# A change to a kernel

A Trainium2 kernel in raw Bass. Each change is traced through the code before it is run; then its result is given, and at the end why.

## The inputs

From the reference program:

~~~python
kernel_name = 'mk_flamingo_gated_d1_seqx_r4_c39f7c'
~~~

The reference program's inputs, by name, type and shape:

~~~text
x: float32 [16, 112, 256]
ctx_1024: float32 [16, 375, 256]
g_xattn: float32 [1]
g_ffn: float32 [1]
L0_xattn_Wq: float32 [256, 1024]
L0_xattn_Wkv: float32 [256, 2048]
L0_xattn_Wo: float32 [1024, 256]
L0_xattn_ln1_w: float32 [256]
L0_xattn_ln1_b: float32 [256]
L0_xattn_ln2_w: float32 [256]
L0_xattn_ln2_b: float32 [256]
L0_ffn_gate_w: float32 [4, 256]
L0_ffn_eg: float32 [4, 688, 256]
L0_ffn_eu: float32 [4, 688, 256]
L0_ffn_ed: float32 [4, 256, 688]
L0_ffn_sg: float32 [688, 256]
L0_ffn_su: float32 [688, 256]
L0_ffn_sd: float32 [256, 688]
~~~

## The kernel

This version passes the check below. Parts that the changes do not touch are left out, as marked.

~~~python
from contextlib import ExitStack
import concourse.bass as bass
from concourse import mybir
ALU = mybir.AluOpType
ACT = mybir.ActivationFunctionType
AX = mybir.AxisListType
F32 = mybir.dt.float32
F32R = mybir.dt.float32r
EPS = 1e-5
P = 128
DH = 64
KT = 4
CT = 3
PAIRS = 8
GB = 4
def flamingo_block(nc, x, ctx_in, g_xattn, g_ffn, Wq, Wkv, Wo, ln_wb,
                   gate_wT, gateT, upT, downT, out):
    B, L, D = x.shape
    S = ctx_in.shape[1]
    INNER = Wq.shape[1]
    E1, _, I = gateT.shape
    E = E1 - 1
    C = D // P
    SK = S + L
    KW = (SK + KT - 1) // KT * KT
    KR = KW // KT
    SR = S // CT
    H = INNER // DH
    assert H == 2 * PAIRS and S % CT == 0 and KW - SK == 1 and C == 2
    N = B * L
    GT = GB * L
    G = B // GB
    MS = [116] * 4 + [112] * 2
# ... lines 34 to 38 left out
    SPLIT = lambda t: t.bitcast(F32)
    with ExitStack() as life:
        def sem(name):
            return life.enter_context(nc.semaphore(name))
        def sb(stack, name, shape, dt=F32):
            return stack.enter_context(nc.sbuf_tensor(name, shape, dt))
# ... lines 45 to 49 left out
        neghalf = sb(life, "neghalf", [P, CT])
# ... lines 51 to 57 left out
        one = ExitStack()
        wkv_h = sb(one, "wkv_h", [P, C, 2 * INNER], F32R)
        wkv_l = sb(one, "wkv_l", [P, C, 2 * INNER], F32R)
        wq = sb(one, "wq", [P, C, INNER])
        lnw = sb(one, "lnw", [P, 4, C])
        ctx_raw = sb(one, "ctx_raw", [SR, CT, D])
        rows = sb(one, "rows", [SR, CT + 1, D])
        st = sb(one, "st", [SR, CT + 1, 6])
        mv = sb(one, "mv", [SR, CT + 1, 2])
        ve = sb(one, "ve", [SR, CT + 1])
        rstd = sb(one, "rstd", [SR, CT + 1])
        lst = sb(one, "lst", [L, 6])
        lmv = sb(one, "lmv", [L, 2])
        lve = sb(one, "lve", [L, 1])
        lrstd = sb(one, "lrstd", [L, 1])
        val = sb(one, "val", [P, C, KW])
# ... lines 74 to 84 stand in the diff
        rsum = sb(one, "rsum", [L, H])
        rinv = sb(one, "rinv", [L, H])
        prob = sb(one, "prob", [L, 4, KW])
        probT = sb(one, "probT", [KR, 4, KT, L])
        o_h = sb(one, "o_h", [P, PAIRS, L], F32R)
        o_l = sb(one, "o_l", [P, PAIRS, L], F32R)
        one.close()
# ... lines 92 to 118 left out
        bank = [life.enter_context(nc.psum_tensor(f"bank{i}", [P, 512], F32)) for i in range(8)]
        bS = bank[0:2]
        bT = bank[2:4]
        bK, bV, bO, bM = bank[4:8]
        gb, ub, yb = bank[0:2], bank[4:6], [bank[6], bank[2]]
        rb = [bank[3], bank[7]]
        x_in, ctx_loaded, small_in, wq_in, out_done = map(sem, (
            "x_in", "ctx_loaded", "small_in", "wq_in", "out_done"))
        wk_in, wv_in, wo_in = map(sem, ("wk_in", "wv_in", "wo_in"))
# ... lines 128 to 143 stand in the diff
            "fstats", "faggr", "fve_done", "frstd_done", "frow_done", "ft_done", "xnT_done"))
        xn_hi_done, xn_lo_done, gated = map(sem, ("xn_hi_done", "xn_lo_done", "gated"))
        route, route_exp, comb_t, comb_c, comb_out = map(sem, (
            "route", "route_exp", "comb_t", "comb_c", "comb_out"))
        cb_in = [sem(f"cb_in{i}") for i in range(2)]
        ffw_in, ffw_hi, ffw_lo, gw_in = map(sem, ("ffw_in", "ffw_hi", "ffw_lo", "gw_in"))
        gate_mm, up_mm, silu_done, h_mul, h_hi_done, h_lo_done, down_mm, y_out, acc_done = map(sem, (
            "gate_mm", "up_mm", "silu_done", "h_mul", "h_hi_done", "h_lo_done", "down_mm", "y_out",
            "acc_done"))
# ... lines 153 to 159 stand in the diff
        W0 = 1
        F0 = 1
        H0 = 2
        D0 = 1
        Y0 = 1
        A0 = 1
        ROUTED = 12
        def piece(g):
            return (P, bass.ds(g * I, I)), (MS[0], bass.ds(g * D + GUW, D))
        LAST = ((MS[4], slice(GUW + 4 * D, FW)),)
# ... lines 170 to 183 stand in the diff
            load_ctx(0)
            sp.dma_start(x1[:, :, :], x.rearrange("b l d -> l b d")).then_inc(x_in, 16)
            sp.dma_start(lnw[:, :, :], ln_wb).then_inc(small_in, 16)
            sp.dma_start(gates[:, 0:1], g_xattn.rearrange("(a n) -> a n", a=1).broadcast_to((P, 1))
                         ).then_inc(small_in, 16)
            sp.dma_start(gates[:, 1:2], g_ffn.rearrange("(a n) -> a n", a=1).broadcast_to((P, 1))
                         ).then_inc(small_in, 16)
            for c in range(C):
                sp.dma_start(raw[:, c * INNER:(c + 1) * INNER],
                             Wkv[c * P:(c + 1) * P, 0:INNER]).then_inc(wk_in, 16)
            sp.dma_start(wq[:, :, :], Wq.rearrange("(c p) n -> p c n", p=P)).then_inc(wq_in, 16)
            for c in range(C):
                sp.dma_start(raw[:, (C + c) * INNER:(C + c + 1) * INNER],
                             Wkv[c * P:(c + 1) * P, INNER:2 * INNER]).then_inc(wv_in, 16)
            load_ctx(1)
            sp.wait_ge(wk_lo, C)
            sp.dma_start(raw[:, 0:PAIRS * D].rearrange("p (j d) -> p j d", j=PAIRS),
                         Wo.rearrange("(j p) d -> p j d", p=P)).then_inc(wo_in, 16)
            with sp.Fori(2, B) as t:
                load_ctx(t)
            def load_expert(k):
                gate = gateT[k, :, :].rearrange("(c p) i -> p c i", p=P)
                up = upT[k, :, :].rearrange("(c p) i -> p c i", p=P)
                for n, w in enumerate((gate, up)):
                    sp.dma_start(raw[:, n * C * I:(n + 1) * C * I].rearrange("p (c i) -> p c i", c=C),
                                 w).then_inc(ffw_in, 16)
                for m0, m1 in ((0, 4), (4, M6)):
                    sp.dma_start(
# ... lines 212 to 214 left out
            def load_comb(k):
                sp.dma_start(cb[k % 2][:, :],
                             comb_dram[(k - 1) * B:k * B, :].rearrange("b l -> (b l)")
                             .partition_broadcast(P)).then_inc(cb_in[k % 2], 16)
            sp.wait_ge(wv_lo, C)
            sp.wait_ge(wo_lo, 1)
            load_expert(0)
            sp.wait_ge(x1_done, X0 + B)
            sp.dma_start(gw[:, :, :], gate_wT.rearrange("(c p) e -> p c e", p=P)
                         ).then_inc(gw_in, 16)
            sp.wait_ge(ffw_lo, PIECES)
            load_expert(1)
            sp.wait_ge(comb_c, 1)
            sp.dma_start(comb_dram, combT[:, :]).then_inc(comb_out, 16)
            sp.wait_ge(comb_out, 16)
            sp.wait_ge(xn_lo_done, G)
            load_comb(1)
            load_comb(2)
            for k in range(2, E1):
                sp.wait_ge(ffw_lo, PIECES * k)
                load_expert(k)
                if k >= 3:
                    sp.wait_ge(y_out, Y0 + C * G * (k - 1))
                    load_comb(k)
            QB = B // 4
            for q in range(4):
                sp.wait_ge(fin, QB * (q + 1))
                sp.dma_start(out[q * QB:(q + 1) * QB, :, :].rearrange("b l d -> l b d"),
                             x1[:, q * QB:(q + 1) * QB, :]).then_inc(out_done, 16)
            sp.wait_ge(out_done, 64)
        @block.tensor
        def _(pe):
            def three(out_ap, w_hi, w_lo, m_hi, m_lo, start, stop):
                pe.matmul(out_ap, w_hi, m_hi, start=start, stop=False)
                pe.matmul(out_ap, w_hi, m_lo, start=False, stop=False)
                return pe.matmul(out_ap, w_lo, m_hi, start=False, stop=stop)
            def turn_rows(t, c, bank_free):
                pe.wait_ge(rows_done, t + 1)
                for s, at_least in bank_free:
                    pe.wait_ge(s, at_least)
                for r in range(CT + 1):
                    n = SR if r < CT else L
                    mm = pe.transpose(bM[:, r * SR:r * SR + n], rows[0:n, r, c * P:(c + 1) * P],
                                      ident[0:n, 0:n])
                mm.then_inc(kvt_done, 1)
            def project_q(t, half, bank_free):
                pe.wait_ge(xq_done, t + 1)
                for s, at_least in bank_free:
                    pe.wait_ge(s, at_least)
                for i in range(4):
                    j = 4 * half + i
                    for c in range(C):
                        mm = pe.matmul(bM[:, i * L:(i + 1) * L], wq[:, c, j * P:(j + 1) * P],
                                       xq[:, c, :], start=(c == 0), stop=(c == C - 1))
                mm.then_inc(qproj, 1)
            def project_k(t, j):
                if j == 0:
# ... lines 272 to 281 stand in the diff
            def project_v(t, i, half):
                last = (i, half) == (PAIRS // 2 - 1, 1)
# ... lines 284 to 290 stand in the diff
                        s = 2 * half + n
                        cols = slice(INNER + 2 * P * i, INNER + 2 * P * (i + 1))
                        keys = slice(s * KR, (s + 1) * KR)
                        mm = three(to[0:KR, n * 2 * P:(n + 1) * 2 * P], kv_h[:, c, keys],
                                   kv_l[:, c, keys], wkv_h[:, c, cols], wkv_l[:, c, cols],
                                   c == 0, c == C - 1)
# ... lines 297 to 320 stand in the diff
                    pe.wait_ge(o_lo_done, O0 + 2 * b + j // 4)
                for s in range(KT):
                    for u in range(2):
                        mm = pe.matmul(bO[DH * u:DH * (u + 1), (j % 4) * L:(j % 4 + 1) * L],
                                       v[:, s, P * j + DH * u:P * j + DH * (u + 1)],
                                       probT[:, (2 * j + u) % 4, s, :],
                                       start=(s == 0), stop=(s == KT - 1))
                mm.then_inc(pv_done, 1)
            def project_out(b, bank_free):
                pe.wait_ge(o_lo_done, O0 + 2 * b + 2)
                for s, at_least in bank_free:
                    pe.wait_ge(s, at_least)
                for j in range(PAIRS):
# ... lines 334 to 341 stand in the diff
                mm.then_inc(ft_done, 1)
            def batch(b, before, next1, next2):
                for j in range(PAIRS):
                    if j > 0:
                        scores(b, j)
                        turn(b, j - 1)
                    if next1:
                        project_k(b + 1, j)
                        if j >= 2:
# ... lines 351 to 367 stand in the diff
                    project_v(b + 1, 3, 1)
# ... lines 369 to 375 stand in the diff
            pe.wait_ge(wq_in, 16)
            project_q(0, 0, [(val_done, 2)])
            pe.wait_ge(wk_lo, C)
# ... lines 379 to 389 stand in the diff
            for i in range(PAIRS // 2):
                project_v(0, i, 0)
                project_v(0, i, 1)
            pe.wait_ge(wo_lo, 1)
            batch(0, False, True, True)
            with pe.Fori(1, B - 2) as b:
                batch(b, True, True, True)
            batch(B - 2, True, True, False)
            batch(B - 1, True, False, False)
            def hidden(k, wt, g, m):
                n = (k * G + g) * M6 + m
                pe.wait_ge(h_mul, n + 1)
                if m == 0:
                    pe.wait_ge(ffw_lo, PIECES * k + PIECES - 1)
                    if isinstance(k, int):
                        pe.wait_ge(xn_lo_done, g + 1)
                for part, to, done in ((0, gb, gate_mm), (1, ub, up_mm)):
                    for c in range(C):
                        cols = slice((C * part + c) * I + MO[m], (C * part + c) * I + MO[m] + MS[m])
                        tok = bass.ds(g * GT, GT)
                        mm = three(to[m % 2][0:MS[m], 0:GT], w_h[wt][:, cols], w_l[wt][:, cols],
                                   xn_h[:, c, tok], xn_l[:, c, tok], c == 0, c == C - 1)
                    mm.then_inc(done, 1)
            def down(k, wt, g, m):
# ... lines 414 to 419 left out
                for c in range(C):
                    cols = slice(GUW + m * D + c * P, GUW + m * D + (c + 1) * P)
                    mm = three(yb[c][:, 0:GT], w_h[wt][0:MS[m], cols], w_l[wt][0:MS[m], cols],
                               h_h[0:MS[m], m, :], h_l[0:MS[m], m, :], m == 0, m == M6 - 1)
                mm.then_inc(down_mm, 1)
            def group(k, wt, g):
                for m in range(M6):
                    hidden(k, wt, g, m)
                    if 1 <= m < M6 - 2:
                        down(k, wt, g, m - 1)
                for m in range(M6 - 3, M6):
                    down(k, wt, g, m)
            def expert(k, wt):
                with pe.Fori(0, G) as g:
# ... lines 434 to 440 stand in the diff
                for c in range(C):
                    mm = pe.matmul(bank[3][0:L, b * E:(b + 1) * E], xnT[:, c, b * L:(b + 1) * L],
                                   gw[:, c, :], start=(c == 0), stop=(c == C - 1))
            mm.then_inc(gated, 1)
            with pe.Fori(G // 2, G) as g:
                group(0, 0, g)
            pe.wait_ge(route, ROUTED)
            pe.transpose(bM[0:E * B, 0:L], comb[:, :, :].rearrange("l e b -> l (e b)"),
# ... lines 449 to 452 left out
            for b in range(B):
# ... lines 454 to 457 left out
                for c in range(C):
                    mm = pe.transpose(rb[u][0:L, c * P:(c + 1) * P],
                                      accT[:, c, b * L:(b + 1) * L], ident[:, :])
                mm.then_inc(yt_done, 1)
        @block.scalar
        def _(act):
            def split_w(dst, src, loaded, at_least, done):
                act.wait_ge(loaded, at_least)
                act.activation(dst, src, ACT.Copy).then_inc(done, 1)
            def values_in(t, c):
                act.wait_ge(kvt_done, 2 * t + c + 1)
                if not (isinstance(t, int) and t == 0):
                    act.wait_ge(kv_hi_done, t)
                    act.wait_ge(kv_lo_done, t)
                    act.wait_ge(xq_done, t)
                act.activation(val[:, c, 0:S], bM[:, 0:S], ACT.Identity,
                               bias=lnw[:, 1, c:c + 1], scale=lnw[:, 0, c:c + 1])
                act.activation(val[:, c, S:SK], bM[:, S:SK], ACT.Identity,
                               bias=lnw[:, 3, c:c + 1], scale=lnw[:, 2, c:c + 1]
# ... lines 477 to 483 stand in the diff
                    act.wait_ge(pv_done, V0 + PAIRS * (t - 1) + 2 * i + 2)
                src = bK if (i, half) == (PAIRS // 2 - 1, 1) else bV
                act.activation(v[:, 2 * half:2 * half + 2, 2 * P * i:2 * P * (i + 1)],
                               src[0:KR, :].rearrange("p (s n) -> p s n", s=2), ACT.Copy
# ... lines 488 to 498 stand in the diff
                    act.activation(prob[:, h % 4, 0:SK], bS[u][0:L, 0:SK], ACT.Exp,
                                   bias=nmax[:, h:h + 1], accum_out=rsum[:, h:h + 1]
                                   ).then_inc(exped, 1)
            def heads_hi(b, half):
                act.wait_ge(pv_done, V0 + PAIRS * b + 4 * half + 4)
                act.wait_ge(wo_done, W0 + b)
                act.activation(o_h[:, 4 * half:4 * half + 4, :],
                               bO[:, 0:4 * L].rearrange("p (j l) -> p j l", j=4), ACT.Copy
                               ).then_inc(o_hi_done, 1)
            def residual_out(b):
                act.wait_ge(ft_done, F0 + b + 1)
                act.activation(xnT[:, :, bass.ds(b * L, L)],
                               bM[:, 0:C * L].rearrange("p (c l) -> p c l", c=C), ACT.Copy
                               ).then_inc(xnT_done, 1)
            def weights_hi(wt, parts):
                for n, cols in parts:
                    i = act.activation(w_h[wt][0:n, cols], raw[0:n, cols], ACT.Copy)
                i.then_inc(ffw_hi, 1)
# ... lines 517 to 524 stand in the diff
                            act.wait_ge(ffw_in, 64)
                            act.wait_ge(vproj, PAIRS * B)
                            act.wait_ge(qproj, 2 * B)
                        weights_hi(0, piece(j - 1) if j < PIECES else LAST)
                    if next1:
                        keys_hi(b + 1, j)
                        if j >= 2:
                            values_out(b + 1, (j - 2) // 2, j % 2)
                        if j == 4:
                            queries_hi(b + 1, 0)
                    if j == 4:
                        heads_hi(b, 0)
                    if next2 and j >= 5 and j < 7:
# ... lines 538 to 543 stand in the diff
                    values_out(b + 1, 3, 1)
                    exps(b + 1, 0)
            act.wait_ge(small_in, 48)
            act.wait_ge(const_set, 4)
            act.activation(tgate[:, :], gates[:, :], ACT.Tanh).then_inc(tanh_done, 1)
            for c in range(C):
                split_w(wkv_h[:, c, 0:INNER], raw[:, c * INNER:(c + 1) * INNER],
# ... lines 551 to 553 left out
            for c in range(C):
                split_w(wkv_h[:, c, INNER:2 * INNER], raw[:, (C + c) * INNER:(C + c + 1) * INNER],
                        wv_in, 16 * C, wv_hi)
            queries_hi(0, 0)
            for j in range(PAIRS):
# ... lines 559 to 561 left out
                if j == 1:
                    exps(0, 0)
# ... lines 564 to 577 left out
            def group(k, wt, g):
# ... lines 579 to 588 left out
                if k == 0:
                    act.wait_ge(down_mm, D0 + (k * G + g + 1) * M6)
                    for c in range(C):
                        act.activation(accT[:, c, bass.ds(g * GT, GT)], yb[c][:, 0:GT],
                                       ACT.Copy).then_inc(y_out, 1)
# ... lines 594 to 605 left out
            act.wait_ge(x1_done, X0 + B)
# ... lines 607 to 611 left out
            act.activation(ex[:, :, :], lg[:, :, :], ACT.Exp).then_inc(route_exp, 1)
            for g in range(G // 2 + 1, G):
                group(0, 0, g)
            weights_hi(1, LAST)
            expert(1, 1)
            expert(2, 0)
            expert(3, 1)
# ... lines 619 to 630 stand in the diff
                for n, r in TILES:
                    i = dve.bn_aggr(mv[0:n, r, :], st[0:n, r, :])
                i.then_inc(aggr, 1)
                dve.wait_ge(aggr, t + 1)
# ... lines 635 to 650 stand in the diff
                plain(dve)
                dve.bn_aggr(lmv[:, :], lst[:, :]).then_inc(laggr, 1)
                dve.wait_ge(laggr, t + 1)
                dve.tensor_scalar(lve[:, :], lmv[:, 1:2], EPS, None, ALU.add
                                  ).then_inc(lvar_eps, 1)
            def latent_norm(t):
                dve.wait_ge(lrstd_done, t + 1)
                dve.tensor_scalar(rows[0:L, CT, :], rows[0:L, CT, :], lmv[:, 0:1], lrstd[:, 0:1],
                                  ALU.subtract, ALU.mult).then_inc(rows_done, 1)
            def split_lo(dst, full, hi, waits, done):
                for s, at_least in waits:
                    dve.wait_ge(s, at_least)
                dve.tensor_tensor(dst, full, SPLIT(hi), ALU.subtract).then_inc(done, 1)
            def values_in_hi(t):
                dve.wait_ge(val_done, 2 * t + 2)
                if not (isinstance(t, int) and t == 0):
# ... lines 667 to 681 stand in the diff
                    dve.wait_ge(scored, H * b + h + 1)
                    dve.tensor_reduce(nmax[:, h:h + 1], bS[u][0:L, 0:SK], AX.X, ALU.max,
                                      negate=True).then_inc(maxed, 1)
# ... lines 685 to 696 stand in the diff
                         o_h[:, js, :], [(o_hi_done, 2 * b + half + 1)], o_lo_done)
            def rows_of(b):
                return x1[:, bass.ds(b, 1), :].rearrange("p a d -> p (a d)")
            def residual(b):
                dve.wait_ge(wo_done, W0 + b + 1)
                dve.scalar_tensor_tensor(rows_of(b), bM[0:L, 0:D], tgate[0:L, 0:1], rows_of(b),
                                         ALU.mult, ALU.add).then_inc(x1_done, 1)
            def residual_stats(b):
                dve.wait_ge(x1_done, X0 + b + 1)
# ... lines 706 to 712 left out
            def residual_norm(b):
                dve.wait_ge(frstd_done, b + 1)
                dve.wait_ge(ft_done, F0 + b)
                dve.tensor_scalar(frow[:, :], rows_of(b), fmv[:, 0:1], frstd[:, 0:1],
                                  ALU.subtract, ALU.mult).then_inc(frow_done, 1)
            def tokens_hi(g):
                tok = slice(g * GT, (g + 1) * GT)
                dve.tensor_copy(xn_h[:, :, tok], xnT[:, :, tok]).then_inc(xn_hi_done, 1)
            def batch(b, before, next1, next2):
# ... lines 722 to 729 stand in the diff
                        keys_lo(b + 1, j)
                        if j == 4:
                            queries_lo(b + 1, 0)
                    if j == 4:
                        heads_lo(b, 0)
                    if before and j == 0:
                        residual_stats(b - 1)
# ... lines 737 to 752 stand in the diff
                    dve.wait_ge(xnT_done, GB)
                    tokens_hi(0)
                if next2:
                    values_in_hi(b + 2)
                if next1:
                    maxima(b + 1, 0)
                    invert(b + 1, 0)
                    invert(b + 1, 1)
# ... lines 761 to 767 stand in the diff
                         wkv_h[:, c, 0:INNER], [(wk_hi, c + 1)], wk_lo)
            values_in_hi(0)
            queries_lo(0, 0)
            for j in range(PAIRS):
                keys_lo(0, j)
                if j == 0:
                    queries_lo(0, 1)
                    row_stats(1)
                if j == 1:
# ... lines 777 to 783 stand in the diff
            batch(0, False, True, True)
            with dve.Fori(1, B - 2) as b:
                batch(b, True, True, True)
            batch(B - 2, True, True, False)
            batch(B - 1, True, False, False)
            residual_stats(B - 1)
            dve.wait_ge(xnT_done, (G - 1) * GB)
# ... lines 791 to 806 left out
            def route_step(n):
# ... lines 808 to 812 left out
                if n == 1:
                    i = dve.tensor_tensor(lg[:, :, :], scores, over_e(lmax[:, :]), ALU.subtract)
# ... lines 815 to 819 left out
                if n == 4:
                    i = dve.tensor_tensor(sc[:, :, :], ex[:, :, :], over_e(wsum[:, :]), ALU.mult)
# ... lines 822 to 827 left out
                if n == 7:
                    i = dve.scalar_tensor_tensor(wsel[:, :, :], rank[:, :, :], 1.5, sc[:, :, :],
                                                 ALU.is_lt, ALU.mult)
# ... lines 831 to 836 left out
                if n == 11:
                    i = dve.tensor_tensor(comb[:, :, :].rearrange("p e b -> p b e"),
                                          wsel[:, :, :], over_e(wsum[:, :]), ALU.mult)
                i.then_inc(route, 1)
            def group(k, wt, g, steps=()):
                for m in range(M6):
# ... lines 843 to 846 left out
                    dve.tensor_tensor(hf[0:MS[m], m % 2, :], ub[m % 2][0:MS[m], 0:GT],
                                      sl[0:MS[m], m % 2, :], ALU.mult).then_inc(h_mul, 1)
# ... lines 849 to 852 left out
                    split_lo(h_l[0:MS[m], m, :], hf[0:MS[m], m % 2, :], h_h[0:MS[m], m, :],
# ... lines 854 to 856 left out
            def weighted(k, wt, g):
                dve.wait_ge(down_mm, D0 + (k * G + g + 1) * M6)
                dve.wait_ge(acc_done, A0 + C * ((k - 1) * G + g))
                for c in range(C):
                    dve.tensor_tensor(ytmp[:, c, :], yb[c][:, 0:GT],
                                      cb[wt][:, bass.ds(g * GT, GT)], ALU.mult
# ... lines 863 to 871 left out
            dve.wait_ge(xnT_done, B)
# ... lines 873 to 876 left out
            dve.tensor_copy(combT[:, :], bM[0:E * B, 0:L]).then_inc(comb_c, 1)
# ... lines 878 to 880 left out
            with dve.Fori(0, B // 2) as i:
                for u in range(2):
                    b = 2 * i + u
                    dve.wait_ge(yt_done, b + 1)
                    dve.scalar_tensor_tensor(rows_of(b), rb[u][0:L, 0:D], tgate[0:L, 1:2],
                                             rows_of(b), ALU.mult, ALU.add).then_inc(fin, 1)
        @block.gpsimd
        def _(pool):
            pool.memset(ident[:, :], 0.0).then_inc(ident0, 1)
            pool.memset(neghalf[:, :], -0.5).then_inc(const_set, 1)
            pool.memset(val[:, :, SK:KW], 0.0).then_inc(const_set, 1)
            pool.memset(prob[:, :, SK:KW], 0.0).then_inc(const_set, 1)
            pool.wait_ge(ident0, 1)
# ... lines 894 to 900 stand in the diff
                pool.sem_inc(s, start)
            pool.wait_ge(const_set, 4)
            def power(dst, src, cols):
                return pool.tensor_tensor(dst, src, cols, ALU.pow)
            def row_rstd(t):
                pool.wait_ge(var_eps, t + 1)
                power(rstd[:, 0:CT], ve[:, 0:CT], neghalf[0:SR, 0:CT])
                power(rstd[0:L, CT:CT + 1], ve[0:L, CT:CT + 1], neghalf[0:L, 0:1]
                      ).then_inc(rstd_done, 1)
# ... lines 910 to 912 left out
            def normalise(b, j):
                for u in range(2):
                    h = 2 * j + u
                    pool.wait_ge(inverted, H * b + h + 1)
                    plain(pool)
                    pool.tensor_scalar(prob[:, h % 4, 0:SK], prob[:, h % 4, 0:SK],
                                       rinv[:, h:h + 1], 1.0, ALU.mult, ALU.mult
                                       ).then_inc(normed, 1)
            def queries_in(t):
                pool.wait_ge(val_done, 2 * t + 2)
                if not (isinstance(t, int) and t == 0):
# ... lines 924 to 926 left out
            def values_in_lo(t):
                pool.wait_ge(kv_hi_done, t + 1)
                pool.tensor_tensor(kv_l[:, :, :], val[:, :, :], SPLIT(kv_h[:, :, :]),
                                   ALU.subtract).then_inc(kv_lo_done, 1)
# ... lines 931 to 933 left out
            def weights_lo(wt, count, parts):
                pool.wait_ge(ffw_hi, count)
                for n, cols in parts:
                    i = pool.tensor_tensor(w_l[wt][0:n, cols], raw[0:n, cols],
                                           SPLIT(w_h[wt][0:n, cols]), ALU.subtract)
                i.then_inc(ffw_lo, 1)
            def tokens_lo(g):
                tok = slice(g * GT, (g + 1) * GT)
                pool.wait_ge(xn_hi_done, g + 1)
                pool.tensor_tensor(xn_l[:, :, tok], xnT[:, :, tok], SPLIT(xn_h[:, :, tok]),
                                   ALU.subtract).then_inc(xn_lo_done, 1)
            def batch(b, before, next1, next2):
                for j in range(PAIRS):
                    if before and j == 1:
# ... lines 948 to 950 left out
                    if not next1 and 1 <= j <= PIECES:
# ... lines 952 to 959 left out
                if next1:
# ... lines 961 to 965 left out
            for c in range(C):
                pool.wait_ge(wv_hi, c + 1)
                pool.tensor_tensor(wkv_l[:, c, INNER:2 * INNER],
                                   raw[:, (C + c) * INNER:(C + c + 1) * INNER],
                                   SPLIT(wkv_h[:, c, INNER:2 * INNER]), ALU.subtract
# ... lines 971 to 977 left out
            pool.tensor_tensor(wo_l[:, :, :], raw[:, 0:PAIRS * D].rearrange("p (j d) -> p j d", j=PAIRS),
                               SPLIT(wo_h[:, :, :]), ALU.subtract).then_inc(wo_lo, 1)
# ... lines 980 to 1015 left out
        both = np.concatenate([np.asarray(shared)[None], np.asarray(routed)])
# ... lines 1017 to 1037 left out
~~~

## The check

Each version is built for the chip and then run in the instruction-level simulator with its race detector on. The run must end, and the outputs must be finite and agree with the reference within bounds. A version can fail by a data race, a semaphore race, a deadlock, NaN or inf, wrong values, a read of memory that it has not written, or a refusal by the build. The simulator fills memory that was never written with NaN and refuses most reads of bytes that still belong to an earlier tile.

## Change 1, to the kernel above

~~~diff
--- before.py
+++ after.py
@@ -74,11 +74,10 @@
         kv_h = sb(one, "kv_h", [P, C, KW], F32R)
         kv_l = sb(one, "kv_l", [P, C, KW], F32R)
         xq = sb(one, "xq", [P, C, L])
-        k_h = sb(one, "k_h", [P, PAIRS, KW], F32R)
-        k_l = sb(one, "k_l", [P, PAIRS, KW], F32R)
+        keys = sb(one, "keys", [P, PAIRS, 2, KW], F32R)
         wo_h = sb(one, "wo_h", [P, PAIRS, D], F32R)
         wo_l = sb(one, "wo_l", [P, PAIRS, D], F32R)
-        q_h = sb(one, "q_h", [P, PAIRS, L], F32R)
+        q_h = sb(one, "q_h", [P, PAIRS, 2, L], F32R)
         q_l = sb(one, "q_l", [P, PAIRS, L], F32R)
         v = sb(one, "v", [KR, KT, INNER])
         nmax = sb(one, "nmax", [L, H])
@@ -128,16 +127,17 @@
         wk_hi, wk_lo, wv_hi, wv_lo, wo_hi, wo_lo = map(sem, (
             "wk_hi", "wk_lo", "wv_hi", "wv_lo", "wo_hi", "wo_lo"))
         ident0, const_set, tanh_done = map(sem, ("ident0", "const_set", "tanh_done"))
-        stats, aggr, var_eps, rstd_done, lat_done = map(sem, (
-            "stats", "aggr", "var_eps", "rstd_done", "lat_done"))
+        stats, aggr, var_eps, rstd_done, lat_done, ctx_norm = map(sem, (
+            "stats", "aggr", "var_eps", "rstd_done", "lat_done", "ctx_norm"))
         lstats, laggr, lvar_eps, lrstd_done, rows_done = map(sem, (
             "lstats", "laggr", "lvar_eps", "lrstd_done", "rows_done"))
         kvt_done, val_done, kv_hi_done, kv_lo_done, xq_done = map(sem, (
             "kvt_done", "val_done", "kv_hi_done", "kv_lo_done", "xq_done"))
         kproj, k_hi_done, k_lo_done, vproj, v_out, qproj, q_hi_done, q_lo_done = map(sem, (
             "kproj", "k_hi_done", "k_lo_done", "vproj", "v_out", "qproj", "q_hi_done", "q_lo_done"))
-        scored, maxed, exped, inverted, normed, turned, turned_out = map(sem, (
-            "scored", "maxed", "exped", "inverted", "normed", "turned", "turned_out"))
+        scored, maxed, exped, inverted, normed, turned, q_dup_done = map(sem, (
+            "scored", "maxed", "exped", "inverted", "normed", "turned", "q_dup_done"))
+        turned_out = [sem(f"turned_out{u}") for u in range(2)]
         pv_done, o_hi_done, o_lo_done, wo_done, x1_done = map(sem, (
             "pv_done", "o_hi_done", "o_lo_done", "wo_done", "x1_done"))
         fstats, faggr, fve_done, frstd_done, frow_done, ft_done, xnT_done = map(sem, (
@@ -153,7 +153,7 @@
         yt_done, fin, waited = map(sem, ("yt_done", "fin", "waited"))
         S0 = 1
         T0 = 3
-        C0 = 2
+        C0 = 1
         V0 = 2
         O0 = 1
         X0 = 1
@@ -170,14 +170,17 @@
         PIECES = 5
         def plain(eng):
             eng.sem_inc(waited, 1)
+        def q_split(n):
+            return [(q_lo_done, n), (q_dup_done, n)]
+        def key_bank(t, j):
+            return bV if isinstance(t, int) and t == 0 and j % 2 else bK
+        HEAD = [slice(DH * u, DH * (u + 1)) for u in range(2)]
         block = life.enter_context(nc.Block())
         @block.sync
         def _(sp):
             def load_ctx(t):
-                if not isinstance(t, int):
-                    sp.wait_ge(lat_done, t)
-                elif t > 0:
-                    sp.wait_ge(lat_done, t)
+                if not (isinstance(t, int) and t == 0):
+                    sp.wait_ge(ctx_norm, CT * t)
                 sp.dma_start(ctx_raw[:, :, :],
                              ctx_in[bass.ds(t, 1), :, :].rearrange("a (c p) d -> p (a c) d", p=SR)
                              ).then_inc(ctx_loaded, 16)
@@ -272,10 +275,12 @@
                     pe.wait_ge(kv_lo_done, t + 1)
                     if not (isinstance(t, int) and t == 0):
                         pe.wait_ge(v_out, PAIRS * t)
-                else:
+                elif not (isinstance(t, int) and t == 0):
                     pe.wait_ge(k_lo_done, PAIRS * t + j)
+                elif j > 1:
+                    pe.wait_ge(k_lo_done, j - 1)
                 for c in range(C):
-                    mm = three(bK[:, 0:KW], wkv_h[:, c, j * P:(j + 1) * P],
+                    mm = three(key_bank(t, j)[:, 0:KW], wkv_h[:, c, j * P:(j + 1) * P],
                                wkv_l[:, c, j * P:(j + 1) * P], kv_h[:, c, :], kv_l[:, c, :],
                                c == 0, c == C - 1)
                 mm.then_inc(kproj, 1)
@@ -284,7 +289,10 @@
                 to = bK if last else bV
                 if last:
                     pe.wait_ge(k_lo_done, PAIRS * (t + 1))
-                elif i or half:
+                elif i == half == 0:
+                    if isinstance(t, int) and t == 0:
+                        pe.wait_ge(k_lo_done, PAIRS)
+                else:
                     pe.wait_ge(v_out, PAIRS * t + 2 * i + half)
                 for n in range(2):
                     for c in range(C):
@@ -297,24 +305,27 @@
                 mm.then_inc(vproj, 1)
             def scores(b, j):
                 pe.wait_ge(k_lo_done, PAIRS * b + j + 1)
-                pe.wait_ge(q_lo_done, 2 * b + j // 4 + 1)
+                for s, at_least in q_split(2 * b + j // 4 + 1):
+                    pe.wait_ge(s, at_least)
                 for u in range(2):
                     pe.wait_ge(exped, H * b + 2 * j + u)
-                    half = slice(DH * u, DH * (u + 1))
-                    three(bS[u][0:L, 0:KW], q_h[half, j, :], q_l[half, j, :],
-                          k_h[half, j, :], k_l[half, j, :], True, True).then_inc(scored, 1)
+                    pe.matmul(bS[u][0:L, 0:KW], q_h[:, j, u, :], keys[:, j, u, :],
+                              start=True, stop=False)
+                    pe.matmul(bS[u][0:L, 0:KW], q_l[HEAD[u], j, :], keys[HEAD[u], j, u, :],
+                              start=False, stop=True).then_inc(scored, 1)
             def turn(b, j):
                 for u in range(2):
                     n = H * b + 2 * j + u
                     pe.wait_ge(normed, n + 1)
-                    pe.wait_ge(turned_out, n + 1)
+                    pe.wait_ge(turned_out[u], PAIRS * b + j + 1)
                     for s in range(KT):
                         mm = pe.transpose(bT[u][0:KR, s * L:(s + 1) * L],
                                           prob[:, (2 * j + u) % 4, s * KR:(s + 1) * KR],
                                           ident[0:L, 0:L])
                     mm.then_inc(turned, 1)
             def weigh(b, j):
-                pe.wait_ge(turned_out, C0 + H * b + 2 * j + 2)
+                for u in range(2):
+                    pe.wait_ge(turned_out[u], C0 + PAIRS * b + j + 1)
                 if j % 2 == 0:
                     pe.wait_ge(v_out, PAIRS * b + j + 2)
                 if j % 4 == 0:
@@ -334,8 +345,10 @@
                     mm = three(bM[0:L, 0:D], o_h[:, j, :], o_l[:, j, :], wo_h[:, j, :],
                                wo_l[:, j, :], j == 0, j == PAIRS - 1)
                 mm.then_inc(wo_done, 1)
-            def turn_ffn(b):
+            def turn_ffn(b, bank_free):
                 pe.wait_ge(frow_done, b + 1)
+                for s, at_least in bank_free:
+                    pe.wait_ge(s, at_least)
                 for c in range(C):
                     mm = pe.transpose(bM[:, c * L:(c + 1) * L], frow[:, c * P:(c + 1) * P],
                                       ident[0:L, 0:L])
@@ -351,17 +364,17 @@
                             project_v(b + 1, (j - 2) // 2, j % 2)
                     if j > 0:
                         weigh(b, j - 1)
-                    if before and j == 2:
-                        turn_ffn(b - 1)
-                    if next1 and j == 4:
-                        project_q(b + 1, 0, [(xnT_done, b)] if before else [])
+                    if next1 and j == 1:
+                        project_q(b + 1, 0, [(x1_done, X0 + b)])
+                    if before and j == 4:
+                        turn_ffn(b - 1, q_split(2 * b + 3) if next1 else [])
                     if next2 and j == 5:
-                        turn_rows(b + 2, 0, [(q_lo_done, 2 * b + 3)])
+                        turn_rows(b + 2, 0, [(xnT_done, b)] if before else q_split(2 * b + 3))
                     if next2 and j == 6:
                         turn_rows(b + 2, 1, [(val_done, 2 * b + 5)])
                 if next1:
                     project_q(b + 1, 1, [(val_done, 2 * b + 6)] if next2
-                              else [(q_lo_done, 2 * b + 3)])
+                              else [(xnT_done, b)])
                 turn(b, PAIRS - 1)
                 if next1:
                     project_v(b + 1, 3, 0)
@@ -369,7 +382,7 @@
                 weigh(b, PAIRS - 1)
                 if next1:
                     scores(b + 1, 0)
-                project_out(b, [(q_lo_done, 2 * b + 4)] if next1 else [(xnT_done, b)])
+                project_out(b, q_split(2 * b + 4) if next1 else [(xnT_done, b)])
             pe.wait_ge(const_set, 4)
             turn_rows(0, 0, [])
             turn_rows(0, 1, [(val_done, 1)])
@@ -379,11 +392,11 @@
             for j in range(PAIRS):
                 project_k(0, j)
                 if j == 0:
-                    project_q(0, 1, [(q_lo_done, 1)])
+                    project_q(0, 1, q_split(1))
                 if j == 1:
                     scores(0, 0)
                 if j == 2:
-                    turn_rows(1, 0, [(q_lo_done, 2)])
+                    turn_rows(1, 0, q_split(2))
                 if j == 3:
                     turn_rows(1, 1, [(val_done, 3)])
             pe.wait_ge(wv_lo, C)
@@ -434,7 +447,7 @@
                     group(k, wt, g)
             with pe.Fori(0, G // 2) as g:
                 group(0, 0, g)
-            turn_ffn(B - 1)
+            turn_ffn(B - 1, [])
             pe.wait_ge(gw_in, 16)
             pe.wait_ge(xnT_done, B)
             for b in range(B):
@@ -477,7 +490,9 @@
                                ).then_inc(val_done, 1)
             def keys_hi(t, j):
                 act.wait_ge(kproj, PAIRS * t + j + 1)
-                act.activation(k_h[:, j, :], bK[:, 0:KW], ACT.Copy).then_inc(k_hi_done, 1)
+                for u in range(2):
+                    act.activation(keys[HEAD[u], j, u, :], key_bank(t, j)[HEAD[u], 0:KW], ACT.Copy
+                                   ).then_inc(k_hi_done, 1)
             def values_out(t, i, half):
                 act.wait_ge(vproj, PAIRS * t + 2 * i + half + 1)
                 if not (isinstance(t, int) and t == 0):
@@ -488,11 +503,22 @@
                                ).then_inc(v_out, 1)
             def queries_hi(t, half):
                 act.wait_ge(qproj, 2 * t + half + 1)
-                act.activation(q_h[:, 4 * half:4 * half + 4, :],
-                               bM[:, 0:4 * L].rearrange("p (j l) -> p j l", j=4), ACT.Copy,
-                               scale=DH ** -0.5).then_inc(q_hi_done, 1)
-            def exps(b, j):
+                for done, moved in ((q_hi_done, 0), (q_dup_done, 1)):
+                    for u in range(2):
+                        i = act.activation(q_h[HEAD[u ^ moved], 4 * half:4 * half + 4, u, :],
+                                           bM[HEAD[u], 0:4 * L].rearrange("p (j l) -> p j l", j=4),
+                                           ACT.Copy, scale=DH ** -0.5)
+                    i.then_inc(done, 1)
+            def turned_copy(b, j):
+                act.wait_ge(turned, T0 + H * b + 2 * j + 1)
+                act.wait_ge(pv_done, PAIRS * b + j + 1)
+                act.activation(probT[:, 2 * j % 4, :, :],
+                               bT[0][0:KR, 0:KT * L].rearrange("p (s l) -> p s l", s=KT), ACT.Copy
+                               ).then_inc(turned_out[0], 1)
+            def exps(b, j, copy=False):
                 for u in range(2):
+                    if copy and u == 1:
+                        turned_copy(b, j - 1)
                     h = 2 * j + u
                     act.wait_ge(maxed, H * b + h + 1)
                     act.wait_ge(turned, H * b + h)
@@ -517,8 +543,8 @@
             def batch(b, before, next1, next2):
                 for j in range(PAIRS):
                     if j > 0:
-                        exps(b, j)
-                    if before and j == 2:
+                        exps(b, j, True)
+                    if before and j == 5:
                         residual_out(b - 1)
                     if not next1 and 1 <= j <= PIECES:
                         if j == 1:
@@ -538,6 +564,7 @@
                         values_in(b + 2, j - 5)
                 if next1:
                     queries_hi(b + 1, 1)
+                turned_copy(b, PAIRS - 1)
                 heads_hi(b, 1)
                 if next1:
                     values_out(b + 1, 3, 0)
@@ -619,12 +646,15 @@
             last_expert(4)
         @block.vector
         def _(dve):
-            TILES = [(SR, r) for r in range(CT)] + [(L, CT)]
-            def row_stats(t):
-                dve.wait_ge(ctx_loaded, 16 * (t + 1))
+            TILES = [(L, CT)] + [(SR, r) for r in range(CT)]
+            def row_stats(t, part=(0, 1)):
                 xt = x1[:, bass.ds(t, 1), :].rearrange("p a d -> p (a d)")
-                for n, r in TILES:
+                if 0 in part:
+                    dve.wait_ge(ctx_loaded, 16 * (t + 1))
+                for n, r in [t for i in part for t in TILES[2 * i:2 * i + 2]]:
                     i = dve.bn_stats(st[0:n, r, :], ctx_raw[:, r, :] if r < CT else xt)
+                if 1 not in part:
+                    return
                 i.then_inc(stats, 1)
                 dve.wait_ge(stats, t + 1)
                 plain(dve)
@@ -635,16 +665,19 @@
                 dve.tensor_scalar(ve[:, 0:CT], mv[:, 0:CT, 1], EPS, None, ALU.add)
                 dve.tensor_scalar(ve[0:L, CT:CT + 1], mv[0:L, CT, 1:2], EPS, None, ALU.add
                                   ).then_inc(var_eps, 1)
-            def row_norm(t):
-                dve.wait_ge(rstd_done, t + 1)
-                if not (isinstance(t, int) and t == 0):
-                    dve.wait_ge(kvt_done, 2 * t)
+            def row_norm(t, part):
                 xt = x1[:, bass.ds(t, 1), :].rearrange("p a d -> p (a d)")
-                for n, r in TILES:
-                    i = dve.tensor_scalar(rows[0:n, r, :], ctx_raw[:, r, :] if r < CT else xt,
-                                          mv[0:n, r, 0:1], rstd[0:n, r:r + 1],
-                                          ALU.subtract, ALU.mult)
-                i.then_inc(lat_done, 1)
+                if part == 0:
+                    dve.wait_ge(rstd_done, t + 1)
+                    if not (isinstance(t, int) and t == 0):
+                        dve.wait_ge(kvt_done, 2 * t)
+                for n, r in TILES[2 * part:2 * part + 2]:
+                    dve.tensor_scalar(rows[0:n, r, :], ctx_raw[:, r, :] if r < CT else xt,
+                                      mv[0:n, r, 0:1], rstd[0:n, r:r + 1],
+                                      ALU.subtract, ALU.mult
+                                      ).then_inc(lat_done if r == CT else ctx_norm, 1)
+                if part == 1:
+                    return
                 dve.wait_ge(lat_done, t + 1)
                 dve.bn_stats(lst[:, :], rows[0:L, CT, :]).then_inc(lstats, 1)
                 dve.wait_ge(lstats, t + 1)
@@ -667,15 +700,21 @@
                     dve.wait_ge(vproj, PAIRS * t)
                 dve.tensor_copy(kv_h[:, :, :], val[:, :, :]).then_inc(kv_hi_done, 1)
             def keys_lo(t, j):
-                split_lo(k_l[:, j, :], bK[:, 0:KW], k_h[:, j, :],
-                         [(k_hi_done, PAIRS * t + j + 1)], k_lo_done)
+                for u in range(2):
+                    dve.wait_ge(k_hi_done, H * t + 2 * j + u + 1)
+                    i = dve.tensor_tensor(keys[HEAD[1 - u], j, u, :],
+                                          key_bank(t, j)[HEAD[u], 0:KW],
+                                          SPLIT(keys[HEAD[u], j, u, :]), ALU.subtract)
+                i.then_inc(k_lo_done, 1)
             def queries_lo(t, half):
                 dve.wait_ge(q_hi_done, 2 * t + half + 1)
                 js = slice(4 * half, 4 * half + 4)
-                dve.scalar_tensor_tensor(q_l[:, js, :],
-                                         bM[:, 0:4 * L].rearrange("p (j l) -> p j l", j=4),
-                                         DH ** -0.5, SPLIT(q_h[:, js, :]), ALU.mult, ALU.subtract
-                                         ).then_inc(q_lo_done, 1)
+                for u in range(2):
+                    i = dve.scalar_tensor_tensor(
+                        q_l[HEAD[u], js, :],
+                        bM[HEAD[u], 0:4 * L].rearrange("p (j l) -> p j l", j=4), DH ** -0.5,
+                        SPLIT(q_h[HEAD[u], js, u, :]), ALU.mult, ALU.subtract)
+                i.then_inc(q_lo_done, 1)
             def maxima(b, j):
                 for u in range(2):
                     h = 2 * j + u
@@ -685,12 +724,12 @@
             def invert(b, h):
                 dve.wait_ge(exped, S0 + H * b + h + 1)
                 dve.reciprocal(rinv[:, h:h + 1], rsum[:, h:h + 1]).then_inc(inverted, 1)
-            def turned_copy(b, h):
-                dve.wait_ge(turned, T0 + H * b + h + 1)
-                dve.wait_ge(pv_done, PAIRS * b + h // 2 + 1)
-                dve.tensor_copy(probT[:, h % 4, :, :],
-                                bT[h % 2][0:KR, 0:KT * L].rearrange("p (s l) -> p s l", s=KT)
-                                ).then_inc(turned_out, 1)
+            def turned_copy(b, j):
+                dve.wait_ge(turned, T0 + H * b + 2 * j + 2)
+                dve.wait_ge(pv_done, PAIRS * b + j + 1)
+                dve.tensor_copy(probT[:, (2 * j + 1) % 4, :, :],
+                                bT[1][0:KR, 0:KT * L].rearrange("p (s l) -> p s l", s=KT)
+                                ).then_inc(turned_out[1], 1)
             def heads_lo(b, half):
                 js = slice(4 * half, 4 * half + 4)
                 split_lo(o_l[:, js, :], bO[:, 0:4 * L].rearrange("p (j l) -> p j l", j=4),
@@ -722,8 +761,7 @@
                 for j in range(PAIRS):
                     if j > 0:
                         maxima(b, j)
-                        turned_copy(b, 2 * j - 2)
-                        turned_copy(b, 2 * j - 1)
+                        turned_copy(b, j - 1)
                         invert(b, 2 * j)
                         invert(b, 2 * j + 1)
                     if next1:
@@ -737,16 +775,15 @@
                     if before and j == 1:
                         residual_norm(b - 1)
                     if next2:
-                        if j == 2:
-                            row_stats(b + 2)
-                        if j == 3:
-                            row_norm(b + 2)
+                        if j in (1, 2):
+                            row_stats(b + 2, (j - 1,))
+                        if j in (3, 4):
+                            row_norm(b + 2, j - 3)
                         if j == 4:
                             latent_norm(b + 2)
                 if next1:
                     queries_lo(b + 1, 1)
-                turned_copy(b, H - 2)
-                turned_copy(b, H - 1)
+                turned_copy(b, PAIRS - 1)
                 heads_lo(b, 1)
                 if not next1:
                     dve.wait_ge(scored, H * B)
@@ -761,7 +798,8 @@
                 residual(b)
             dve.wait_ge(x_in, 16)
             row_stats(0)
-            row_norm(0)
+            row_norm(0, 0)
+            row_norm(0, 1)
             latent_norm(0)
             for c in range(C):
                 split_lo(wkv_l[:, c, 0:INNER], raw[:, c * INNER:(c + 1) * INNER],
@@ -777,7 +815,8 @@
                     maxima(0, 0)
                     invert(0, 0)
                     invert(0, 1)
-                    row_norm(1)
+                    row_norm(1, 0)
+                    row_norm(1, 1)
                     latent_norm(1)
             values_in_hi(1)
             dve.wait_ge(tanh_done, 1)
@@ -894,7 +933,8 @@
             pool.affine_select(out=ident[:, :], in_=ident[:, :], compare_op=ALU.not_equal,
                                fill=1.0, base=0, pattern=[[-1, P]], channel_multiplier=1
                                ).then_inc(const_set, 1)
-            for s, start in ((exped, S0), (turned, T0), (turned_out, C0), (pv_done, V0),
+            for s, start in ((exped, S0), (turned, T0), (pv_done, V0),
+                             (turned_out[0], C0), (turned_out[1], C0),
                              (o_lo_done, O0), (x1_done, X0), (wo_done, W0), (ft_done, F0),
                              (h_mul, H0), (h_lo_done, H0),
                              (down_mm, D0), (y_out, Y0), (acc_done, A0)):
~~~

### Trace

1. Hunks in order.
- Buffers: `k_h`, `k_l` become `keys` [P, PAIRS, 2, KW]; `q_h` gains an axis of 2.
- Semaphores: `ctx_norm`, `q_dup_done` added; `turned_out` becomes two, and `C0` goes from 2 to 1.
- Helpers: `q_split`, `key_bank`, `HEAD`; `load_ctx` waits on `ctx_norm`.
- PE: `project_k(0, j)` alternates bK and bV; `project_v` start wait; two-matmul `scores`; `turn`/`weigh` waits; `turn_ffn` moves from j=2 to 4; `project_q(b+1, 0)` from j=4 to 1; bM waits altered.
- ACT: `keys_hi` by halves, `queries_hi` as four copies, new `turned_copy` for even heads, `residual_out` from j=2 to 5.
- DVE: `row_stats`/`row_norm` split, `keys_lo`/`queries_lo` by halves, `turned_copy` for odd heads only.
- Pool: initial increments for both `turned_out`.

2. Algebra of `scores`. `keys[HEAD[u], j, u]` holds k_hi and `keys[HEAD[1-u], j, u]` holds k_lo of head u. `q_h[:, j, u]` holds q_hi of head u in both halves, since the second pass writes `HEAD[u ^ 1]` from `bM[HEAD[u]]`. The 128-row matmul gives q_hi·k_hi + q_hi·k_lo, and the 64-row one, `q_l[HEAD[u]]` against `keys[HEAD[u]]`, adds q_lo·k_hi. These are the old three products. Start is on the first and stop on the second, both over the same bS[u] columns, so the `has_written` rule holds. Every byte of both 128-row operands is written.

3. Operand legality. ACT and DVE move 64 partitions from start 0 to 64 and back; each operand's partitions come from dim 0. `keys_lo` and `queries_lo` have one PSUM and one SBUF tensor input, so the two-SBUF-quadrant hang does not apply. The 64-row matmul starts at partition 0 or 64, as the old ones did. Space: `keys` equals the old pair; `q_h` adds 32·L bytes, at most 4 KiB as KT·L fits one bank. The total cannot be formed from the printed lines. The FFN overlay lines are left out.

4. `keys` ordering. `keys_hi` increments `k_hi_done` twice per pair; `keys_lo` waits H·t+2j+u+1, so pair 0 waits 1 then 2, pair 7 waits 15, 16. u=0 on DVE reads bank partitions 0-63 while ACT may read 64-127: different quadrants, which the Trainium skill's PSUM page measured clean. For overwriting, `keys_hi(b+1, j)` follows `kproj` of `project_k(b+1, j)`, issued after `scores(b, j)`, and matmuls complete in order.

5. Prologue banks. `project_k(0, 1)` into bV has no wait, and it is bV's first use. j=2 into bK waits `k_lo_done` 1, j=3 into bV waits 2, j=7 waits 6: each is the pair two before. `project_v(0, 0, 0)` waits 8. `project_k(1, 0)` uses bK after `v_out` 8. No bank is overwritten early.

6. `turned_out`. Before `turn(b, j)` each semaphore must show 8b+j+1 = C0 plus all earlier pairs; (0,0) passes at 1. `weigh` asks one more. ACT waits `turned` 3+16b+2j+1 and DVE 3+16b+2j+2, the right head each. `pv_done` ≥ 8b+j+1 with V0=2 means `weigh(j-2)` finished, the last user of those probT slots.
Could ACT deadlock, with the copy between its two exps? PE issues `scores(b, j)`, which needs exps of pair j-1, then `turn(b, j-1)`, which needs normed heads of j-1 and copies of j-2, all earlier. After the loop, the copy of pair 7 precedes `heads_hi(b, 1)`, which needs `weigh(b, 7)`. The chain is acyclic.

7. bM, middle trip b.
- j=1: `project_q(b+1, 0)` waits `x1_done` 1+b, so `residual(b-1)` has read it.
- j=4: `turn_ffn(b-1)` waits `q_split(2b+3)`, both readers of the former.
- j=5: `turn_rows(b+2, 0)` waits `xnT_done` b, incremented by `residual_out(b-1)` at ACT's j=5.
- j=6: `val_done` 2b+5; then `project_q(b+1, 1)` on 2b+6; `project_out` on `q_split(2b+4)`.
For b=0 no `turn_ffn` exists, and `q_split(3)` covers j=5; `xq_done` 2 for `project_q(1, 0)` implies `val_done` 4. For B-2 `project_q` waits `xnT_done` b. For B-1, `turn_ffn` has an empty list, but `frow_done` follows `residual(B-2)`. Each overwrite is covered.

8. Does moving `project_q` to j=1 let q_h be overwritten under `scores(b, 2..3)`? `queries_hi(b+1, 0)` still runs at ACT's j=4, after `exps(b, 4)`, whose `maxed` wait follows DVE's `scored` wait on heads 8 and 9. The DVE write follows `maxima(b, 4)` likewise. Closed.
Does PE stall? At j=4 `scores`, `turn`, `project_k`, `project_v`, `weigh` precede `turn_ffn`, so ACT and DVE can reach the queries. At j=1 PE needs `xq_done` b+2; the Pool position of `queries_in(b+1)` is left out. `values_in` of the next batch waits for it, and `kv_lo_done` b+2 is already needed at j=0, but the place is not proven.

9. bM readers. DVE `queries_lo` starts at `q_hi_done`, while ACT still makes the duplicates, both reading `bM[HEAD[u]]`. Nothing orders these two reads. The Trainium skill's PSUM page says ScalarE-read against VectorE-read on one bank × quadrant raises `PSUM_COLLISION` on the chip. For memory contents, read with read has no conflict, and both `q_lo_done` and `q_dup_done` guard the next PE write. Whether the simulator's detector counts read-read overlap is not shown. This stays open as a hazard.

10. Row splits. `row_stats(b+2, (0,))` at j=1 handles the latent tile and context 0, and `(1,)` the rest; the inner `t` of the comprehension does not leak. `stats` rises once. `row_norm` part 0 waits `rstd_done` and `kvt_done` 2t, then `lat_done` before reading the latent row; part 1 at j=4 precedes `latent_norm`, whose `rows_done` on the in-order DVE covers all tiles. `ctx_norm` rises by 3 per t, so `load_ctx(t)` at 3t follows every read of `ctx_raw`. `row_stats` at j=1 needs `load_ctx(b+2)`, freed by `row_norm(b+1, 1)` in batch b-1 or the prologue.

11. Name check: `project_v` has a local `keys` slice, which shadows the buffer only there, where the buffer is not used. Both `turned_out` get their start from Pool.

12. Weighing. No value, count or cycle fault follows from printed lines. The riskiest new access is the duplicate read of bM beside `queries_lo`; its writes are closed for `scores` and for bM reuse by `q_split`. If anything fails, it is most likely that read-read bank overlap, then a stall at the unseen `queries_in`. The forecast is a pass with that reservation.

Verdict before the run: it passes the check (chance of passing: 70 in 100).

### Result

The version failed with a data race.

~~~text
PsumBankConflict: PSUM bank conflict (core 0): DVE READ(bank7) and the earlier Activation READ(bank7) both use PSUM bank 7, partitions 0-31, and nothing orders them: the earlier instruction is Activation instruction #12 and engine DVE is only synchronized with Activation instructions through #11.
Prior Instruction I-2987 : ACT Activation out=[dt.float32r@q_h_set+114688:[[1792, 64], [224, 4], [1, 112]]] in=[dt.float32@bank7_set:[[512, 64], [1, 448]], 0, 0.125, 0] func=ActivationFunctionType.Copy 
Current Instruction I-4094 : DVE TensorScalarPtr wait:S[q_hi_done]>=1 out=[dt.float32r@q_l_set:[[896, 64], [1, 448]]] in=[dt.float32@bank7_set:[[512, 64], [1, 448]], 0.125, dt.float32@q_h_set:[[1792, 64], [224, 4], [1, 112]]] op0=AluOpType.mult reverse0=False op1=AluOpType.subtract reverse1=False apply_transpose=False is_tensor_scalar_addr=False is_scalar_tensor_tensor=True is_tensor_tensor_scan=False negate_second_output=False 
~~~

## Trying a fix

Step 9 found this: Activation #12, the first duplicate, reads bank7 (bM) partitions 0-63 into `q_h` at +114688, partition 64. DVE's `queries_lo` waits only `q_hi_done`>=1, which covers #11. It needs `q_dup_done` too, for both duplicates.

~~~diff
--- before.py
+++ after.py
@@ -709,4 +709,5 @@
             def queries_lo(t, half):
                 dve.wait_ge(q_hi_done, 2 * t + half + 1)
+                dve.wait_ge(q_dup_done, 2 * t + half + 1)
                 js = slice(4 * half, 4 * half + 4)
                 for u in range(2):
~~~

`q_dup_done` rises once per `queries_hi`, on its last copy, so 2t+half+1 puts both DVE reads after all four ACT reads. ACT makes those copies without waiting for `q_lo_done` in between, so no cycle is added. `keys_lo` shares no quadrant with a pending key copy. The remaining risk is a second fault that stopping in the prologue hid, in the moved batch work or the FFN overlay, whose lines are partly left out. Chance of passing: 80 in 100.

The patched version passed the check.

The run confirms that ordering `queries_lo` behind the duplicates is enough for the check; the patched version was not run on a chip. The patch cures the fault. It gives up the overlap of DVE's reads with ACT's duplicate copies, and even the u=0 read now waits for the fourth copy. Raising `q_hi_done` only on that last copy would give the same order.

## Why change 1 failed

The Trainium skill's PSUM page decides the case: it measured ScalarE-read with VectorE-read on one bank and quadrant as `PSUM_COLLISION`, with colliding reads mostly wrong. On the chip the two reads would collide if they overlap in time. Before the change `queries_hi` read bM in a single copy, which itself raised `q_hi_done`, so the wait in `queries_lo` covered every ACT read.

The trace in hindsight. Step 9 found the exact pair and quoted the right rule, then left it open: "Whether the simulator's detector counts read-read overlap is not shown." Step 12 then forecast a pass, calling it only a reservation. The PSUM page includes reads against reads among the colliding pairs, so the rule in hand already decided against the version.

Step 7 closed bM by asking only whether PE's overwrites were covered, so it never compared the two readers. Step 4 shows that the needed test was at hand: there it compared the quadrants of ACT and DVE reads and found them different. The first occurrence needs no loop: `queries_hi(0, 0)` against `queries_lo(0, 0)`.

To carry over. When a change adds another ScalarE read of a PSUM tile after the increment that releases a VectorE reader, check that the two reads are ordered or lie in different banks or quadrants, since reads against reads collide too.
